# A change to a kernel

A Trainium2 kernel in raw Bass. Each change is traced through the code before it is run; then its result is given, and at the end why.

## The inputs

The reference program's inputs, by name, type and shape:

~~~text
x: float32 [12500, 256]
src: int32 [200000]
dst: int32 [200000]
L0_gnn_eps: float32 [1]
L0_gnn_W1: float32 [256, 512]
L0_gnn_b1: float32 [512]
L0_gnn_W2: float32 [512, 256]
L0_gnn_b2: float32 [256]
L0_gnn_gamma: float32 [256]
L0_gnn_beta: float32 [256]
L0_ffn_gate_w: float32 [256, 8]
L0_ffn_gate_b: float32 [8]
L0_ffn_w1: float32 [8, 256, 1024]
L0_ffn_b1: float32 [8, 1024]
L0_ffn_w2: float32 [8, 1024, 256]
L0_ffn_b2: float32 [8, 256]
~~~

## The kernel

This version passes the check below. Parts that the changes do not touch are left out, as marked.

~~~python
from contextlib import ExitStack
import numpy as np
import concourse.bass as bass
from concourse import mybir
ALU = mybir.AluOpType
ACT = mybir.ActivationFunctionType
AX = mybir.AxisListType
RMAX = bass.bass_isa.ReduceOp.max
F32 = mybir.dt.float32
F16 = mybir.dt.float16
I32 = mybir.dt.int32
U32 = mybir.dt.uint32
U8 = mybir.dt.uint8
P = 128
N = 12500
D = 256
NE = 200000
NX = 8
# ... lines 19 to 24 left out
QT = 4
# ... lines 26 to 36 left out
SLOTS = QN * -(-CAP // QN)
SG = SLOTS // QN
ROW = D + 12
# ... lines 40 to 58 left out
def wait_count(engine, sem, value, register, step=1):
    if isinstance(value, int):
        engine.wait_ge(sem, value)
    else:
        engine.wait_ge(sem, register)
# ... lines 64 to 68 left out
def at(q, n=1):
    return bass.ds(q * n, n)
def kernel_program(nc, x, src, dst, src_tail, dst_tail, eps, W1, b1, W2, b2, gamma, beta, gate_w, gate_b,
# ... lines 72 to 74 left out
    with ExitStack() as whole:
# ... lines 76 to 80 left out
        with ExitStack() as gnn:
# ... lines 82 to 84 left out
            src_all = hold("src_all", [P, EP], I32)
            dst_all = hold("dst_all", [P, EP], F32)
            ctl = hold("ctl", [P, NG + 1], I32)
# ... lines 88 to 101 left out
def stage_norm(nc, x, src, dst, src_tail, dst_tail, eps, W1, b1, W2, b2, gamma, beta, table,
               ident, onesf, epsc, nodes, src_all, dst_all, ctl, base, iota, W1s, W2s, b1s, b2s, gam, bet):
    with ExitStack() as ctx:
        def sb(name, shape, dt):
            return ctx.enter_context(nc.sbuf_tensor(name, shape, dt))
        def sem(name):
            return ctx.enter_context(nc.semaphore(name))
# ... lines 109 to 118 left out
        dsti = sb("n_dsti", [P, EP], I32)
# ... lines 120 to 122 left out
        blki = sb("n_blki", [P, 2, NG], I32)
        blks = sb("n_blks", [P, 2, NG], I32)
        sfx = sb("n_sfx", [P, 2, NG + 128], F32)
        sfi = sb("n_sfi", [P, NG], I32)
        sfs = sb("n_sfs", [P, NG], I32)
        packed = sb("n_packed", [P, 2, NG], F32)
        s_x = [sem(f"n_x{j}") for j in range(R5)]
        s_tab = [sem(f"n_tab{j}") for j in range(R5)]
        s_pad, s_src, s_dst, s_w, s_eps = sem("n_pad"), sem("n_src"), sem("n_dst"), sem("n_w"), sem("n_eps_in")
        s_self, s_epsc, s_const, s_id = sem("n_self"), sem("n_epsc"), sem("n_const"), sem("n_id")
        s_stat, s_var, s_std, s_rst, s_xn = sem("n_stat"), sem("n_var"), sem("n_std"), sem("n_rst"), sem("n_xn")
        s_hi, s_term, s_lo = sem("n_hi"), sem("n_term"), sem("n_lo")
        s_ext, s_all, s_rng = sem("n_ext_s"), sem("n_all"), sem("n_rng")
        with nc.Block() as block:
            @block.sync
            def _(sp):
# ... lines 139 to 152 left out
                sp.dma_start(epsb[:, :], eps.unsqueeze(0).broadcast_to((P, 1))).then_inc(s_eps, 16)
# ... lines 154 to 175 left out
            def _(pool):
# ... lines 177 to 190 left out
                def term(q, j, rnd):
                    wait_count(pool, s_xn, q + 1, normed)
                    nc.gpsimd.tensor_tensor(nodes[:, at(q), :].rearrange("p a b -> p (a b)"),
                                            xin[:, j, :, :].rearrange("p t d -> p (t d)"),
                                            selfs[:, 0:1].broadcast_to((P, QT * D)), ALU.mult).then_inc(s_term, 1)
# ... lines 196 to 231 left out
            def _(dve):
                dve.wait_ge(s_eps, 16)
                nc.vector.tensor_scalar(selfs[:, :], epsb[:, :], 1.0, 1.0 / X_SCALE, ALU.add,
                                        ALU.mult).then_inc(s_self, 1)
# ... lines 236 to 248 left out
                def norm(q, j, rnd):
                    dve.wait_ge(s_std, q + 1)
                    nc.vector.reciprocal(rsl[:, j, :], sd[:, j, :]).then_inc(s_rst, 1)
                    dve.wait_ge(s_rst, q * 2 + 1)
                    nc.vector.scalar_tensor_tensor(out=off[:, j, :], in0=mv[:, j, :, 0], scalar=-1.0,
                                                   in1=rsl[:, j, :], op0=ALU.mult, op1=ALU.mult).then_inc(s_rst, 1)
# ... lines 255 to 258 left out
                def ranges(q, j, rnd):
                    if not isinstance(q, int):
                        return
                    if q == 3:
# ... lines 263 to 269 left out
                        nc.vector.tensor_scalar(ext[:, 0, :], low_of[:, :], -1.0, None, ALU.mult).then_inc(s_ext, 1)
                    if q == NQ - R5:
# ... lines 272 to 277 left out
                        nc.vector.tensor_scalar(blki[:, 0, :], allx[:, 0, :], -1.0, None, ALU.mult).then_inc(s_rng, 1)
# ... lines 279 to 289 left out
                        then(nc.vector.tensor_scalar(packed[:, 0, :], blks[:, 1, :], 128.0, 128.0, ALU.mult, ALU.add))
                        then(nc.vector.scalar_tensor_tensor(out=packed[:, 1, :], in0=sfs[:, :], scalar=16384.0,
                                                            in1=packed[:, 0, :], op0=ALU.mult, op1=ALU.add))
                        nc.vector.tensor_tensor(ctl[:, 0:NG], packed[:, 1, :], blks[:, 0, :], ALU.add)
                walk(dve, [(stat, 0), (norm, 1), (low, 2), (ranges, 0)], NQ, R5)
def stage_edges(nc, table, buf, ident, nodes, src_all, dst_all, ctl, base, iota, stats, W1s, W2s, b1s, b2s):
    with ExitStack() as ctx:
        def sb(name, shape, dt):
            return ctx.enter_context(nc.sbuf_tensor(name, shape, dt))
        def psum(name, shape, dt):
            return ctx.enter_context(nc.psum_tensor(name, shape, dt))
        def sem(name):
            return ctx.enter_context(nc.semaphore(name))
# ... lines 303 to 306 left out
        idx = sb("e_idx", [P, RG, GT], I32)
# ... lines 308 to 315 left out
        s_flush = sem("e_flush")
        s_free, s_zero, s_zeroed = sem("e_free"), sem("e_zero_s"), sem("e_zeroed")
        s_idx = [sem(f"e_idx{h}") for h in range(2)]
        s_got = [sem(f"e_got{r}") for r in range(RG)]
        s_hot, s_sum, s_add = sem("e_hot_s"), sem("e_sum"), sem("e_add")
        s_hrow, s_turn, s_hT, s_up, s_mid, s_down, s_h2 = (
            sem("e_hrow_s"), sem("e_turn"), sem("e_hT_s"), sem("e_up_s"), sem("e_mid_s"), sem("e_down_s"),
            sem("e_h2"))
        blocks_of = nodes[:, :, :].rearrange("p q (t d) -> p (q t) d", d=D)
        with nc.Block() as block:
# ... lines 326 to 347 left out
            def _(pool):
# ... lines 349 to 351 left out
                with pool.Fori(0, NG // RG):
                    for r in range(RG):
# ... lines 354 to 358 left out
                        for t in range(GT):
                            pool.indirect_dma_start(
                                got[:, r, t, :], None, table,
                                bass.IndirectOffsetOnAxis(ap=idx[:, r, t:t + 1], axis=0)).then_inc(s_got[r], 16)
# ... lines 363 to 449 left out
            def _(dve):
# ... lines 451 to 467 left out
                def add_sums(back, b):
                    place = dve.snap(place_of(back))
                    row = blocks_of[:, b, :].rearrange("p a d -> p (a d)")
                    return nc.vector.scalar_tensor_tensor(out=row, in0=sums[:, place, 0:D], scalar=1.0 / X_SCALE,
                                                          in1=row, op0=ALU.mult, op1=ALU.add)
# ... lines 473 to 483 left out
                with dve.Fori(0, NG // RG) as it:
                    for r in range(RG):
# ... lines 486 to 489 left out
                        with dve.Fori(first, end) as number:
                            place = dve.snap(place_of(0))
                            b, before = block_no(number), block_no(older)
                            nc.vector.scalar_tensor_tensor(
                                out=hot[:, place, :, :],
                                in0=dst_all[:, at(it * RG + r, GT)].unsqueeze(2).broadcast_to((P, GT, P)),
                                scalar=base[:, b], in1=iota[:, :].unsqueeze(1).broadcast_to((P, GT, P)),
# ... lines 497 to 503 left out
                        with dve.If(dve.snap(done) < whole):
# ... lines 505 to 517 left out
                            with dve.Fori(done, whole) as number:
                                q = quad(number)
                                dve.wait_ge(s_turn, q + 1)
                                nc.vector.tensor_scalar(hrow[:, :, :].rearrange("p t d -> p (t d)"),
                                                        nodes[:, at(q), :].rearrange("p a b -> p (a b)"),
                                                        1.0, None, ALU.mult).then_inc(s_hrow, 1)
# ... lines 524 to 531 left out
def stage_route(nc, x, gate_w, gate_b, buf, out, ident, onesf, epsc, nodes, stats, gam, bet):
    with ExitStack() as ctx:
        def sb(name, shape, dt):
            return ctx.enter_context(nc.sbuf_tensor(name, shape, dt))
        def psum(name, shape, dt):
            return ctx.enter_context(nc.psum_tensor(name, shape, dt))
        def sem(name):
            return ctx.enter_context(nc.semaphore(name))
# ... lines 540 to 551 left out
        row = sb("r_row", [P, R5, QT, ROW], F32)
# ... lines 553 to 570 left out
        slots = sb("r_slots", [P, R5, QT], I32)
# ... lines 572 to 575 left out
        s_gw, s_const, s_tri, s_rows, s_bn = sem("r_gw_s"), sem("r_const"), sem("r_tri_s"), sem("r_rows"), sem("r_bn")
        s_bnsd = sem("r_bnsd")
        s_x = [sem(f"r_x{j}") for j in range(R5)]
        s_out = [sem(f"r_out{j}") for j in range(R5)]
        s_scat = [sem(f"r_scat{j}") for j in range(R5)]
        s_hbn, s_turn, s_x2, s_var, s_std, s_rstd, s_xn, s_back, s_xT, s_logit = (
            sem("r_hbn_s"), sem("r_turn"), sem("r_x2_s"), sem("r_var"), sem("r_std"), sem("r_rstd"), sem("r_xn_s"),
            sem("r_back_s"), sem("r_xT_s"), sem("r_logit_s"))
        s_stat, s_hotv, s_hot, s_count, s_slotv, s_slot, s_node = (
            sem("r_stat"), sem("r_hotv"), sem("r_hot_s"), sem("r_count_s"), sem("r_slotv"), sem("r_slot_s"),
            sem("r_node_s"))
        with nc.Block() as block:
            @block.sync
            def _(sp):
                sp.dma_start(gw[:, :, :], gate_w.rearrange("(k p) e -> p k e", p=P)).then_inc(s_gw, 16)
                sp.dma_start(gb[:, :], gate_b.unsqueeze(0).broadcast_to((P, NX))).then_inc(s_gw, 16)
# ... lines 592 to 600 left out
                def store(q, j, rnd):
                    sp.wait_ge(s_x2, q + 1)
                    if isinstance(q, int) and q == NQ - 1:
                        sp.dma_start(out[q * QN:q * QN + P, :], row[:, j, 0, 0:D]).then_inc(s_out[j], 16)
                        sp.dma_start(out[q * QN + P:N, :], row[0:N - q * QN - P, j, 1, 0:D]).then_inc(s_out[j], 16)
                    else:
                        sp.dma_start(out[at(q, QN), :].rearrange("(t p) d -> p t d", p=P),
                                     row[:, j, :, 0:D]).then_inc(s_out[j], 16)
# ... lines 609 to 612 left out
            def _(pool):
                ready = counter(pool, "r_ready", R5 + 1)
                nc.gpsimd.memset(row[:, :, :, D + 3:D + 4], 0.0).then_inc(s_rows, 1)
# ... lines 616 to 622 left out
                bound = pool.to_reg(NX * SLOTS - 1)
                def scatter(q, j, rnd):
                    wait_count(pool, s_slot, q + 1, ready)
                    for t in range(QT):
                        pool.indirect_dma_start(
                            buf, bass.IndirectOffsetOnAxis(ap=slots[:, j, t:t + 1], axis=0), row[:, j, t, :], None,
                            bounds_check=bound, oob_is_err=False).then_inc(s_scat[j], 16)
                pool.wait_ge(s_rows, 1)
                walk(pool, [(scatter, 0)], NQ, R5)
                for j in range(R5):
                    pool.wait_ge(s_scat[j], 16 * QT * (NQ // R5))
# ... lines 634 to 673 left out
            def _(act):
# ... lines 675 to 685 left out
                def rows(q, j, rnd):
# ... lines 687 to 689 left out
                    for t in range(QT):
                        ins = nc.scalar.activation(xn[:, t, :], row[:, j, t, 0:D], ACT.Identity,
                                                   bias=row[:, j, t, D + 1:D + 2], scale=row[:, j, t, D:D + 1])
# ... lines 693 to 703 left out
            def _(dve):
# ... lines 705 to 708 left out
                nc.vector.reciprocal(bnr[:, :], bns[:, :]).then_inc(s_node, 1)
                dve.wait_ge(s_node, 1)
                nc.vector.tensor_tensor(scale[:, :], bnr[:, :], gam[:, :], ALU.mult).then_inc(s_node, 1)
                dve.wait_ge(s_node, 2)
                nc.vector.tensor_tensor(ms[:, :], bnv[:, :, 0], scale[:, :], ALU.mult).then_inc(s_node, 1)
# ... lines 714 to 719 left out
                def add(q, j, rnd):
# ... lines 721 to 725 left out
                    if not (isinstance(rnd, int) and rnd == 0):
                        dve.wait_ge(s_out[j], rnd * 16)
                        dve.wait_ge(s_scat[j], rnd * (16 * QT))
                    nc.vector.tensor_tensor(row[:, j, :, 0:D], turned[:, :, :], xin[:, j, :, :],
                                            ALU.add).then_inc(s_x2, 1)
                    dve.wait_ge(s_x2, q + 1)
                    for t in range(QT):
                        ins = nc.vector.bn_stats(st[:, j, t, :], row[:, j, t, 0:D])
# ... lines 734 to 738 left out
                def norm(q, j, rnd):
                    dve.wait_ge(s_std, q + 1)
                    nc.vector.reciprocal(row[:, j, :, D], sd[:, j, :]).then_inc(s_rstd, 1)
                    dve.wait_ge(s_rstd, q * 2 + 1)
                    nc.vector.scalar_tensor_tensor(out=row[:, j, :, D + 1], in0=mv[:, j, :, 0], scalar=-1.0,
                                                   in1=row[:, j, :, D], op0=ALU.mult, op1=ALU.mult
                                                   ).then_inc(s_rstd, 1)
                def pick(q, j, rnd):
                    CH = 10
                    def then(k, ins):
                        ins.then_inc(s_hotv, 1)
                        dve.wait_ge(s_hotv, q * CH + k)
                    dve.wait_ge(s_logit, q + 1)
                    if not (isinstance(q, int) and q == 0):
                        dve.wait_ge(s_count, q)
                    then(1, nc.vector.tensor_tensor(lg[:, :, :], logit[:, :, :],
                                                    gb[:, :].unsqueeze(1).broadcast_to((P, QT, NX)), ALU.add))
                    then(2, nc.vector.tensor_reduce(mx[:, :], lg[:, :, :], AX.X, ALU.max))
                    then(3, nc.vector.tensor_tensor(row[:, j, :, D + 4:ROW], lg[:, :, :],
                                                    mx[:, :].unsqueeze(2).broadcast_to((P, QT, NX)), ALU.subtract))
                    then(4, nc.vector.scalar_tensor_tensor(
                        out=cand[:, :, :], in0=row[:, j, :, D + 4:ROW], scalar=0.0,
                        in1=rev[:, :].unsqueeze(1).broadcast_to((P, QT, NX)), op0=ALU.is_ge, op1=ALU.mult))
                    then(5, nc.vector.tensor_reduce(best[:, :], cand[:, :, :], AX.X, ALU.max))
                    nc.vector.tensor_tensor(hot[:, :, :], rev[:, :].unsqueeze(1).broadcast_to((P, QT, NX)),
                                            best[:, :].unsqueeze(2).broadcast_to((P, QT, NX)),
                                            ALU.is_equal).then_inc(s_hotv, 1)
                    then(7, nc.vector.tensor_copy(seen[:, 0, :], seen[:, QT, :]))
                    for t in range(QT - 1):
                        then(8 + t, nc.vector.tensor_tensor(seen[:, t + 1, :], seen[:, t, :], hot[:, t, :], ALU.add))
                    nc.vector.tensor_tensor(seen[:, QT, :], seen[:, QT - 1, :], hot[:, QT - 1, :],
                                            ALU.add).then_inc(s_hot, 1)
                def place(q, j, rnd):
                    CH = 7
                    def then(k, ins):
                        ins.then_inc(s_slotv, 1)
                        dve.wait_ge(s_slotv, q * CH + k)
                    dve.wait_ge(s_count, q + 1)
                    dve.wait_ge(s_hot, q + 1)
                    then(1, nc.vector.tensor_tensor(mine[:, :, :], count[:, :, :], hot[:, :, :], ALU.mult))
                    then(2, nc.vector.tensor_reduce(pos[:, :], mine[:, :, :], AX.X, ALU.add))
                    then(3, nc.vector.scalar_tensor_tensor(out=slot[:, :], in0=best[:, :], scalar=-float(SLOTS),
                                                           in1=pos[:, :], op0=ALU.mult, op1=ALU.add))
                    nc.vector.tensor_scalar(over[:, :], pos[:, :], float(CAP), SKIP, ALU.is_gt,
                                            ALU.mult).then_inc(s_slotv, 1)
                    then(5, nc.vector.tensor_scalar(pad[:, :], node1[:, at(q, QT)], float(N), SKIP, ALU.is_gt,
                                                    ALU.mult))
                    nc.vector.tensor_scalar(row[:, j, :, D + 2], node1[:, at(q, QT)], 1.0, None,
                                            ALU.mult).then_inc(s_slotv, 1)
                    then(7, nc.vector.scalar_tensor_tensor(out=slot2[:, :], in0=slot[:, :],
                                                           scalar=float(NX * SLOTS - 1), in1=over[:, :],
                                                           op0=ALU.add, op1=ALU.add))
                    nc.vector.tensor_tensor(slots[:, j, :], slot2[:, :], pad[:, :], ALU.add).then_inc(s_slot, 1)
                walk(dve, [(place, 4), (add, 1), (pick, 3), (norm, 1)], NQ, R5)
def stage_experts(nc, buf, w1, xb1, w2, xb2, out, ident):
    with ExitStack() as ctx:
        def sb(name, shape, dt):
            return ctx.enter_context(nc.sbuf_tensor(name, shape, dt))
        def psum(name, shape, dt):
            return ctx.enter_context(nc.psum_tensor(name, shape, dt))
        def sem(name):
            return ctx.enter_context(nc.semaphore(name))
        NS = NX * SG
        R8 = 2 * SG
        RR = 4
        RW = R8
        MB = 4
        w1f = sb("x_w1f", [P, DK, F], F32)
        w2f = sb("x_w2f", [P, FC, D], F32)
        b1f = sb("x_b1f", [P, FC], F32)
        w1h = sb("x_w1h", [P, 2, DK, F], F16)
        w1l = sb("x_w1l", [P, 2, DK, F], F16)
        w2h = sb("x_w2h", [P, 2, FC, D], F16)
        w2l = sb("x_w2l", [P, 2, FC, D], F16)
        b1s = sb("x_b1s", [P, 2, FC], F32)
        b2s = sb("x_b2s", [P, 2, D], F32)
        row = sb("x_row", [P, RW, QT, ROW], F32)
        xn = sb("x_xn", [P, QT, D], F32)
        xTh = sb("x_xTh", [P, 2, DK, QN], F16)
        xTl = sb("x_xTl", [P, 2, DK, QN], F16)
        midf = sb("x_midf", [P, MB, QN], F32)
        midh = sb("x_midh", [P, 2, FC, QN], F16)
# ... lines 821 to 829 stand in the diff
        dn1 = sb("x_dn1", [P, QT, D], F32)
        fine = sb("x_fine", [P, QT, D], I32)
        res = sb("x_res", [P, RR, QT, D], F32)
        first_row = sb("x_first_row", [1, NX, SG * QT], F32)
        taken = sb("x_taken", [1, NX, SG * QT], F32)
        tiles = sb("x_tiles", [1, NX // 2, 2], F32)
        words = sb("x_words", [1, NX // 2], I32)
        turned = psum("x_turned", [P, DK, QN], F32)
        up = psum("x_up", [P, MB, QN], F32)
        down = psum("x_down", [P, QT, D], F32)
        s_row = [sem(f"x_row{j}") for j in range(RW)]
        s_scat = [sem(f"x_scat{j}") for j in range(RR)]
        s_zero, s_first, s_tiles, s_w, s_whi, s_split = (
            sem("x_zero"), sem("x_first"), sem("x_tiles_s"), sem("x_w"), sem("x_whi"), sem("x_split"))
        s_xn, s_turn, s_xT, s_xlo, s_up, s_mid, s_mlo, s_down, s_exp, s_meta, s_yv, s_res = (
            sem("x_xn_s"), sem("x_turn"), sem("x_xT_s"), sem("x_xlo"), sem("x_up_s"), sem("x_mid_s"), sem("x_mlo"),
            sem("x_down_s"), sem("x_exp"), sem("x_meta"), sem("x_yv"), sem("x_res_s"))
        def expert(j, rnd):
            return rnd * 2 + j // SG
        def landed(j, rnd):
            return rnd * (R8 // RR) + j // RR + 1
        def tile_counts(engine):
            word = engine.alloc_register("round_word")
            engine.wait_ge(s_tiles, 3)
            def take(s, j, rnd):
                if j == 0:
                    engine.reg_mov(word, engine.value_load(words[0:1, at(rnd)], min_val=0, max_val=1023))
            def branch(own, j, work, skip, narrow=False):
                if j == 0:
                    engine.reg_mov(own, word)
                used = engine.snap(engine.snap(own) % 32) if j < SG else engine.snap(engine.snap(own) // 32)
                with engine.If(used > j % SG * QT):
                    if narrow:
                        with engine.If(used > j % SG * QT + QT // 2):
                            work(QT)
                        with engine.Else():
                            work(QT // 2)
                    else:
                        work()
                with engine.Else():
                    skip()
            return take, branch
        with nc.Block() as block:
            @block.sync
            def _(sp):
                def weights(s, j, rnd):
                    e = expert(j, rnd)
                    if j % SG or (isinstance(s, int) and e + 1 >= NX):
                        return
                    if isinstance(s, int) and e == 0:
                        sp.wait_ge(s_split, 1)
                    else:
                        sp.wait_ge(s_res, e * SG)
                    fetch(e + 1, (j // SG + 1) % 2)
                def fetch(e, h):
                    sp.dma_start(w1f[:, :, :], w1[at(e), :, :].rearrange("a (k p) f -> p (a k) f", p=P)).then_inc(s_w, 16)
                    sp.dma_start(w2f[:, :, :], w2[at(e), :, :].rearrange("a (k p) d -> p (a k) d", p=P)).then_inc(s_w, 16)
                    with nc.allow_non_contiguous_dma(reason="small vector"):
                        sp.dma_start(b1f[:, :], xb1[at(e), :].rearrange("a (c p) -> p (a c)", p=P)).then_inc(s_w, 16)
                    sp.dma_start(b2s[:, h, :], xb2[at(e), :].broadcast_to((P, D))).then_inc(s_w, 16)
                def load(s, j, rnd):
                    if not (isinstance(s, int) and s < RW):
                        sp.wait_ge(s_res, s - RW + 1)
                    sp.dma_start(row[:, j, :, :],
                                 buf[at(s, QN), :].rearrange("(t p) d -> p t d", p=P)).then_inc(s_row[j], 16)
                with nc.allow_non_contiguous_dma(reason="one word of the first slot of each tile"):
                    sp.dma_start(first_row[:, :, :], buf.rearrange("(e g n) d -> n e g d", g=SG * QT, n=P)[0:1, :, :, D + 2]
                                 ).then_inc(s_first, 16)
                fetch(0, 0)
                walk(sp, [(load, 0), (weights, 3)], NS, R8)
            @block.gpsimd
            def _(pool):
                take, branch = tile_counts(pool)
                lows = pool.alloc_register("lows_word")
                ready = counter(pool, "x_ready", R8 + 1 - 3)
                bound = pool.to_reg(N - 1)
                def low_hidden(s, j, rnd):
                    def work():
                        if not (isinstance(s, int) and s < 2):
                            pool.wait_ge(s_down, s - 1)
                        for c in range(FC):
                            pool.wait_ge(s_mid, s * FC + c + 1)
                            nc.gpsimd.tensor_tensor(midl[:, j % 2, c, :], midf[:, c % MB, :], midh[:, j % 2, c, :],
                                                    ALU.subtract).then_inc(s_mlo, 1)
                    def skip():
                        if not (isinstance(s, int) and s == 0):
                            pool.wait_ge(s_mlo, s * FC)
                        pool.sem_inc(s_mlo, FC)
                    branch(lows, j, work, skip)
                def scatter(s, j, rnd):
                    r = j % RR
# ... lines 921 to 927 stand in the diff
                for j in range(RR):
                    pool.wait_ge(s_scat[j], 16 * QT * (NS // RR))
            @block.tensor
            def _(pe):
                take, branch = tile_counts(pe)
                ups = pe.alloc_register("ups_word")
                downs = pe.alloc_register("downs_word")
                def turn(s, j, rnd):
                    pe.wait_ge(s_xn, s + 1)
                    if not (isinstance(s, int) and s == 0):
                        pe.wait_ge(s_xlo, s)
                    for k in range(DK):
                        for t in range(QT):
                            ins = nc.tensor.transpose(turned[:, k, t * P:(t + 1) * P],
                                                      xn[:, t, k * P:(k + 1) * P], ident[:, :])
                    ins.then_inc(s_turn, 1)
                def product_up(s, j, rnd):
                    h = j // SG
                    def work(tiles):
                        pe.wait_ge(s_split, expert(j, rnd) + 1)
                        pe.wait_ge(s_xlo, s + 1)
                        for c in range(FC):
                            cols = slice(c * P, (c + 1) * P)
                            if not (isinstance(s, int) and s == 0 and c < MB):
                                pe.wait_ge(s_mid, s * FC + c + 1 - MB)
                            passes = [(w, x, k) for k in range(DK) for w, x in ((w1h, xTh), (w1h, xTl), (w1l, xTh))]
                            for n, (w, x, k) in enumerate(passes):
                                ins = nc.tensor.matmul(up[:, c % MB, 0:tiles * P], w[:, h, k, cols],
                                                       x[:, j % 2, k, 0:tiles * P],
                                                       start=(n == 0), stop=(n == len(passes) - 1))
                            ins.then_inc(s_up, 1)
                    def skip():
                        if not (isinstance(s, int) and s == 0):
                            pe.wait_ge(s_up, s * FC)
                        pe.sem_inc(s_up, FC)
                    branch(ups, j, work, skip, narrow=True)
                def product_down(s, j, rnd):
                    h = j // SG
                    def work(tiles):
                        pe.wait_ge(s_mlo, s * FC + FC)
                        if not (isinstance(s, int) and s == 0):
                            pe.wait_ge(s_yv, s * 7 - 6)
                        for t in range(tiles):
                            rows = slice(t * P, (t + 1) * P)
                            passes = [(m, w, k) for k in range(FC)
                                      for m, w in ((midh, w2h), (midh, w2l), (midl, w2h))]
                            for n, (m, w, k) in enumerate(passes):
                                ins = nc.tensor.matmul(down[:, t, :], m[:, j % 2, k, rows], w[:, h, k, :],
                                                       start=(n == 0), stop=(n == len(passes) - 1))
                        ins.then_inc(s_down, 1)
                    def skip():
                        if not (isinstance(s, int) and s == 0):
                            pe.wait_ge(s_down, s)
                        pe.sem_inc(s_down, 1)
                    branch(downs, j, work, skip, narrow=True)
                walk(pe, [(take, 0), (turn, 0), (product_up, 1), (product_down, 2)], NS, R8)
            @block.scalar
            def _(act):
                take, branch = tile_counts(act)
                mids = act.alloc_register("mids_word")
                def columns(s, j, rnd):
                    act.wait_ge(s_turn, s + 1)
                    if not (isinstance(s, int) and s < 2):
                        act.wait_ge(s_up, s * FC - FC)
                    nc.scalar.activation(xTh[:, j % 2, :, :], turned[:, :, :], ACT.Identity,
                                         scale=X_SCALE).then_inc(s_xT, 1)
                def expo(s, j, rnd):
                    act.wait_ge(s_row[j], rnd * 16 + 16)
                    if not (isinstance(s, int) and s == 0):
                        act.wait_ge(s_meta, s * 3)
                    nc.scalar.activation(ex[:, :, :], row[:, j, :, D + 4:ROW], ACT.Exp).then_inc(s_exp, 1)
                def hidden(s, j, rnd):
                    h = j // SG
                    def work():
                        if not (isinstance(s, int) and s < 2):
                            act.wait_ge(s_down, s - 1)
                        act.wait_ge(s_split, expert(j, rnd) + 1)
                        for c in range(FC):
                            act.wait_ge(s_up, s * FC + c + 1)
                            if not (isinstance(s, int) and s == 0 and c < MB):
                                act.wait_ge(s_mlo, s * FC + c + 1 - MB)
                            for m in (midf[:, c % MB, :], midh[:, j % 2, c, :]):
                                ins = nc.scalar.activation(m, up[:, c % MB, :], ACT.Relu, bias=b1s[:, h, c:c + 1],
                                                           scale=MID_SCALE / (X_SCALE * W_SCALE))
                            ins.then_inc(s_mid, 1)
                    def skip():
                        if not (isinstance(s, int) and s == 0):
                            act.wait_ge(s_mid, s * FC)
                        act.sem_inc(s_mid, FC)
                    branch(mids, j, work, skip)
                def split(s, j, rnd):
                    e = expert(j, rnd) + 1
                    if j % SG or (isinstance(s, int) and e >= NX):
                        return
                    if not (isinstance(s, int) and e == 1):
                        act.wait_ge(s_down, (e - 1) * SG)
                    high_weights(e, (j // SG + 1) % 2)
                def high_weights(e, h):
                    act.wait_ge(s_w, e * 64 + 64)
                    nc.scalar.activation(w1h[:, h, :, :], w1f[:, :, :], ACT.Identity, scale=W_SCALE)
                    nc.scalar.activation(w2h[:, h, :, :], w2f[:, :, :], ACT.Identity, scale=W_SCALE
                                         ).then_inc(s_whi, 1)
                high_weights(0, 0)
                walk(act, [(take, 0), (expo, 0), (columns, 0), (hidden, 1), (split, 3)], NS, R8)
            @block.vector
            def _(dve):
                dve.wait_ge(s_first, 16)
                nc.vector.tensor_scalar(taken[:, :, :], first_row[:, :, :], 0.5, None, ALU.is_gt).then_inc(s_tiles, 1)
                dve.wait_ge(s_tiles, 1)
                nc.vector.tensor_reduce(tiles[:, :, :].rearrange("p a b -> p (a b)"), taken[:, :, :], AX.X,
                                        ALU.add).then_inc(s_tiles, 1)
                dve.wait_ge(s_tiles, 2)
                nc.vector.scalar_tensor_tensor(out=words[:, :], in0=tiles[:, :, 1], scalar=32.0, in1=tiles[:, :, 0],
                                               op0=ALU.mult, op1=ALU.add).then_inc(s_tiles, 1)
                take, branch = tile_counts(dve)
                ends = dve.alloc_register("ends_word")
                def norm(s, j, rnd):
                    dve.wait_ge(s_row[j], rnd * 16 + 16)
                    if not (isinstance(s, int) and s == 0):
                        dve.wait_ge(s_turn, s)
                    for t in range(QT):
                        ins = nc.vector.tensor_scalar(xn[:, t, :], row[:, j, t, 0:D], row[:, j, t, D:D + 1],
                                                      row[:, j, t, D + 1:D + 2], ALU.mult, ALU.add)
                    ins.then_inc(s_xn, 1)
                def split(s, j, rnd):
                    e = expert(j, rnd) + 1
                    if j % SG or (isinstance(s, int) and e >= NX):
                        return
                    low_weights(e, (j // SG + 1) % 2)
                def low_weights(e, h):
                    dve.wait_ge(s_whi, e + 1)
                    nc.vector.tensor_scalar(b1s[:, h, :], b1f[:, :], MID_SCALE, None, ALU.mult)
                    nc.vector.scalar_tensor_tensor(out=w1l[:, h, :, :], in0=w1f[:, :, :], scalar=W_SCALE,
                                                   in1=w1h[:, h, :, :], op0=ALU.mult, op1=ALU.subtract)
                    nc.vector.scalar_tensor_tensor(out=w2l[:, h, :, :], in0=w2f[:, :, :], scalar=W_SCALE,
                                                   in1=w2h[:, h, :, :], op0=ALU.mult, op1=ALU.subtract
                                                   ).then_inc(s_split, 1)
                def low_columns(s, j, rnd):
                    dve.wait_ge(s_xT, s + 1)
                    nc.vector.scalar_tensor_tensor(out=xTl[:, j % 2, :, :], in0=turned[:, :, :], scalar=X_SCALE,
                                                   in1=xTh[:, j % 2, :, :], op0=ALU.mult, op1=ALU.subtract
# ... lines 1069 to 1082 stand in the diff
                    r = j % RR
                    def then(k, ins):
                        ins.then_inc(s_yv, 1)
                        dve.wait_ge(s_yv, s * 7 + k)
                    def work():
                        dve.wait_ge(s_down, s + 1)
                        dve.wait_ge(s_w, expert(j, rnd) * 64 + 64)
                        then(1, nc.vector.scalar_tensor_tensor(
# ... lines 1091 to 1103 stand in the diff
                        if not isinstance(s, int):
                            dve.reg_add(guard_seen, guard_seen, 7)
                        if not (isinstance(s, int) and s == 0):
                            dve.wait_ge(s_yv, s * 7)
                            dve.wait_ge(s_res, s)
                        dve.sem_inc(s_yv, 7)
                        dve.sem_inc(s_res, 1)
                    branch(ends, j, work, skip)
                low_weights(0, 0)
                dve.wait_ge(s_zero, 1)
                walk(dve, [(take, 0), (norm, 0), (meta, 0), (split, 4), (finish, 3), (low_columns, 0)], NS, R8)
def kernel(x, src, dst, L0_gnn_eps, L0_gnn_W1, L0_gnn_b1, L0_gnn_W2, L0_gnn_b2, L0_gnn_gamma, L0_gnn_beta,
           L0_ffn_gate_w, L0_ffn_gate_b, L0_ffn_w1, L0_ffn_b1, L0_ffn_w2, L0_ffn_b2):
    import concourse.bacc as bacc
    from concourse.bass_utils import run_bass_kernel_spmd
    def edge_tiles(a):
        a = np.asarray(a)
        return np.ascontiguousarray(a[:EFULL * P].reshape(EFULL, P).T), np.ascontiguousarray(a[EFULL * P:, None])
    src_full, src_tail = edge_tiles(src)
    dst_full, dst_tail = edge_tiles(dst)
    arrays = {
        "x": x, "src": src_full, "dst": dst_full, "src_tail": src_tail, "dst_tail": dst_tail, "eps": L0_gnn_eps,
        "W1": L0_gnn_W1, "b1": L0_gnn_b1, "W2": L0_gnn_W2, "b2": L0_gnn_b2, "gamma": L0_gnn_gamma,
        "beta": L0_gnn_beta, "gate_w": L0_ffn_gate_w, "gate_b": L0_ffn_gate_b, "w1": L0_ffn_w1, "xb1": L0_ffn_b1,
        "w2": L0_ffn_w2, "xb2": L0_ffn_b2,
    }
    nc = bacc.Bacc("TRN2", target_bir_lowering=False, num_devices=1)
    ins, aps = {}, {}
    for name, a in arrays.items():
        a = np.ascontiguousarray(a)
        ins[f"in_{name}"] = a
        aps[name] = nc.dram_tensor(f"in_{name}", a.shape, mybir.dt.from_np(a.dtype), kind="ExternalInput").ap()
    out = nc.dram_tensor("out", (N, D), F32, kind="ExternalOutput").ap()
    kernel_program(nc, out=out, **aps)
    return run_bass_kernel_spmd(nc, [ins], core_ids=[0]).results[0]["out"]
~~~

## The check

Each version is built for the chip and then run in the instruction-level simulator with its race detector on. The run must end, and the outputs must be finite and agree with the reference within bounds. A version can fail by a data race, a semaphore race, a deadlock, NaN or inf, wrong values, a read of memory that it has not written, or a refusal by the build. The simulator fills memory that was never written with NaN and refuses most reads of bytes that still belong to an earlier tile. The race detector takes semaphore waits and drains, with what follows from them, as order. Queue order serves between TensorE's matmuls and transposes, except in the row-tile case below; on another engine it does not order a compute instruction's write after an earlier compute instruction's read, whatever the distance. It also counts as data races, when nothing orders them, two engines on one PSUM bank and 32-partition quadrant, reads included; two matmuls from different row tiles of one tiling mode into one bank and quadrant; and two Pool instructions in which different Q7 cores both read or both write the same 16 partitions, the cores being counted from each operand's start partition. A wait on an engine's compute instruction covers its earlier compute instructions. Most reads of SBUF or PSUM bytes last written under another tensor's name are refused, padding included.

## Change 1, to the kernel above

~~~diff
--- before.py
+++ after.py
@@ -821,9 +821,9 @@
         midl = sb("x_midl", [P, 2, FC, QN], F16)
         ex = sb("x_ex", [P, QT, NX], F32)
         tot = sb("x_tot", [P, QT], F32)
-        prob = sb("x_prob", [P, RR, QT], F32)
+        prob = sb("x_prob", [P, RW, QT], F32)
         gone = sb("x_gone", [P, QT], F32)
-        nodei = sb("x_nodei", [P, RR, QT], I32)
+        nodei = sb("x_nodei", [P, RW, QT], I32)
         yb = sb("x_yb", [P, QT, D], F32)
         y = sb("x_y", [P, QT, D], F32)
         up1 = sb("x_up1", [P, QT, D], F32)
@@ -921,7 +921,7 @@
                     wait_count(pool, s_res, s + 1, ready)
                     for t in range(QT):
                         pool.indirect_dma_start(
-                            out, bass.IndirectOffsetOnAxis(ap=nodei[:, r, t:t + 1], axis=0),
+                            out, bass.IndirectOffsetOnAxis(ap=nodei[:, j, t:t + 1], axis=0),
                             res[:, r, t, :], None, bounds_check=bound, oob_is_err=False).then_inc(s_scat[r], 16)
                 nc.gpsimd.memset(res[:, :, :, :], 0.0).then_inc(s_zero, 1)
                 walk(pool, [(take, 0), (low_hidden, 1), (scatter, 3)], NS, R8)
@@ -1069,14 +1069,12 @@
                                                    ).then_inc(s_xlo, 1)
                 def meta(s, j, rnd):
                     dve.wait_ge(s_exp, s + 1)
-                    if not (isinstance(s, int) and s < RR):
-                        dve.wait_ge(s_scat[j % RR], (landed(j, rnd) - 1) * (16 * QT))
                     nc.vector.tensor_reduce(tot[:, :], ex[:, :, :], AX.X, ALU.add).then_inc(s_meta, 1)
                     nc.vector.tensor_scalar(gone[:, :], row[:, j, :, D + 2], 0.5, SKIP, ALU.is_lt,
                                             ALU.mult).then_inc(s_meta, 1)
                     dve.wait_ge(s_meta, s * 3 + 2)
-                    nc.vector.reciprocal(prob[:, j % RR, :], tot[:, :])
-                    nc.vector.scalar_tensor_tensor(out=nodei[:, j % RR, :], in0=row[:, j, :, D + 2], scalar=-1.0,
+                    nc.vector.reciprocal(prob[:, j, :], tot[:, :])
+                    nc.vector.scalar_tensor_tensor(out=nodei[:, j, :], in0=row[:, j, :, D + 2], scalar=-1.0,
                                                    in1=gone[:, :], op0=ALU.add, op1=ALU.add).then_inc(s_meta, 1)
                 guard_seen = counter(dve, "x_guard_seen", (R8 - 3) * 7 + 6)
                 def finish(s, j, rnd):
@@ -1091,13 +1089,15 @@
                             out=yb[:, :, :], in0=down[:, :, :], scalar=1.0 / (MID_SCALE * W_SCALE),
                             in1=b2s[:, j // SG, :].unsqueeze(1).broadcast_to((P, QT, D)), op0=ALU.mult, op1=ALU.add))
                         then(2, nc.vector.tensor_tensor(y[:, :, :], yb[:, :, :],
-                                                        prob[:, r, :].unsqueeze(2).broadcast_to((P, QT, D)), ALU.mult))
+                                                        prob[:, j, :].unsqueeze(2).broadcast_to((P, QT, D)), ALU.mult))
                         nc.vector.tensor_scalar(up1[:, :, :], y[:, :, :], 0.0, 1e4, ALU.is_gt, ALU.mult).then_inc(s_yv, 1)
                         nc.vector.tensor_scalar(dn1[:, :, :], y[:, :, :], 0.0, -1e4, ALU.is_lt, ALU.mult).then_inc(s_yv, 1)
                         then(5, nc.vector.tensor_scalar(fine[:, :, :], y[:, :, :], 0.0, 0.0, ALU.mult, ALU.is_equal))
                         nc.vector.tensor_tensor(up1[:, :, :], up1[:, :, :], dn1[:, :, :], ALU.add).then_inc(s_yv, 1)
                         wait_count(dve, s_yv, s * 7 + 6, guard_seen, 7)
                         then(7, nc.vector.copy_predicated(up1[:, :, :], fine[:, :, :], y[:, :, :]))
+                        if not (isinstance(s, int) and s < RR):
+                            dve.wait_ge(s_scat[r], (landed(j, rnd) - 1) * (16 * QT))
                         nc.vector.tensor_tensor(res[:, r, :, :], up1[:, :, :], row[:, j, :, 0:D],
                                                 ALU.add).then_inc(s_res, 1)
                     def skip():
~~~

### Trace

1. The hunks in order.
 - Hunk 1: `prob` and `nodei` grow from `RR` to `RW` slots of `QT` words.
 - Hunk 2: the output scatter takes its offsets from `nodei[:, j, ...]`; its data stay in `res[:, r, ...]`, its semaphore stays `s_scat[r]`.
 - Hunk 3: `meta` loses its wait on `s_scat[j % RR]` and writes `prob[:, j]` and `nodei[:, j]`.
 - Hunk 4: `finish.work` reads `prob[:, j]` and gains the wait on `s_scat[r]` just before the write of `res[:, r]`. `skip` gains nothing.

2. Sizes. `RW = R8 = 2 * SG` and `RR = 4`. The line defining `CAP` is left out. `landed` uses `R8 // RR`, and the last Pool wait uses `NS // RR`; the slot scheme repeats only if R8 is a multiple of 4, so SG is even. The packing by 32 bounds `SG * QT` below 32, so SG is at most 7. With 12500 nodes over 8 experts, 1562.5 each on average, SG = 4 is the likely value: R8 = 8, NS = 32, 4 rounds. The growth is 2 × 4 slots × 4 words × 4 bytes = 128 bytes per partition, too small to matter. Slot j runs 0..7, within `RW`. The slices keep the shapes `[P, QT]` and `[P, 1]`, so the operands stay legal.

3. First write of the new slots. Is `nodei[:, 5]` written before its scatter reads it? `meta(5)` runs in either branch, because it is a stage of its own in `walk`. `scatter(5)` waits for `s_res` at 6, raised by `finish(5)` three steps later. Between them `meta(6)` waits for `s_exp` at 7, which ACT raises only after `act.wait_ge(s_meta, 18)`; that count includes the last increment of `meta(5)`. `nodei[:, 5]` is therefore written before that scatter. For `prob[:, 5]`, the reciprocal precedes the counted instruction on the same engine, and that wait covers it.

4. `prob` reuse. `meta(s)` at s = 13 writes `prob[:, 5]`, last read by `finish(5)` in `then(2, ...)`. That call waits for `s_yv` at 5·7+2 in the same branch before DVE goes on. If `finish(5)` took `skip`, nothing read the slot. This closes.

5. Moved wait and `res`. Does `finish(s)` wait for the right scatters? For s = 8, j = 0, rnd = 1: `landed` = 1·2 + 0 + 1 = 3, so the value is 2·64 = 128, which is scatters 0 and 4 of ring 0. For s = 31, j = 7, rnd = 3: landed = 6+1+1 = 8, so the value is 448, seven scatters (3, 7, ..., 27). Each is every scatter issued so far on that semaphore, since `scatter(s)` itself needs `s_res` at s+1. No partial mix of two DMAs can satisfy the wait.

6. Could the moved wait hang? `finish(8)` waits for `scatter(4)`, which needs `s_res` at 5 (`finish(4)`, four steps earlier on DVE). Pool reaches `scatter(4)` at its step 7, after `low_hidden(6)`, which needs `s_mid` for tile 6 and `s_down` at 5. None of these depends on `finish(8)`. No cycle arises.

7. `res` in a skipped tile. `skip` writes no `res`, so `scatter(s)` reads what an earlier tile or the memset left. Two scatters of one ring may now be in flight, both only reading `res`. The next `work` on that ring waits for the total of both. `res` is safe.

8. `nodei` reuse. The old `meta(s)` waited in every case for `s_scat[j % RR]`, covering `scatter(s-4)`, the previous reader of its slot. Now `meta(s)` overwrites a slot whose last reader is `scatter(s-8)`. `meta` has no `s_scat` wait. Does one stand earlier on DVE? The walk is `(take, 0), (norm, 0), (meta, 0), (split, 4), (finish, 3), (low_columns, 0)`, so `finish(s-4)` precedes `meta(s)`. If it took `work`, it waited for all scatters of its ring before s-4, including s-8. Example: `meta(15)` writes `nodei[:, 7]`; `finish(11)` with j = 3, rnd = 1 has landed = 3 and waits `s_scat[3]` for 128, which is scatters 3 and 7. For the `work` branch this closes.

9. The `skip` branch of `finish(11)`. It waits for `s_yv` at 77 and `s_res` at 11, both raised by DVE itself, then increments both. No `s_scat` wait remains. Can another DVE wait supply the completion of `scatter(7)`? Only scatters of the same ring count on `s_scat[3]`. `finish(10)` waits on `s_scat[2]`, for scatters 2 and 6. `finish(7)` waits for `scatter(3)` only. `s_row[7]` belongs to a load that waits for `s_res`, not `s_scat`. `s_exp`, `s_turn` and `s_xT` lead to ACT and PE, neither of which waits on `s_scat`.

10. Could Pool's later instructions stand in? PE's `product_down(10)` waits for `s_mlo` from `low_hidden(10)` at Pool step 11, after `scatter(7)` was issued at step 10. That shows the DMA was issued. The Trainium skill's page on DMA gives the completion semaphore as the ordering a kernel author has, with the full increment needed. The DMA instruction carries `nodei` as its offset operand, and its only completion signal is `s_scat[r]`. Whether the detector credits the offset read to Pool at descriptor generation is not settled by the printed lines; if it did, the chain through `s_mlo` could order it. That is the remaining doubt.

11. Is `skip` taken where it matters? The condition is `used > j % SG * QT`. With SG = 4, the fourth group of an expert is skipped when it has at most 12 used tiles, or 1536 nodes. The average is 1562.5, so an expert slightly below average, with at most 1536 nodes, skips it. The exposed cases are s-4 = 7, 11, ..., 27, the last groups of experts 1 to 6. All six escaping would need a close to perfectly balanced gate. With SG = 6 the slot distance is 12; both `finish(s-4)` and `finish(s-8)` would have to skip, but more tail groups would be empty.

12. Values. In time, `scatter(7)` has many steps before `meta(15)`, so its offsets are very probably already consumed. Empty tiles still give offsets beyond `bound` through `gone`, so nothing extra is written to `out`. Wrong values are unlikely; an unordered write is what remains.

13. Weighing. The `res` ring, the counts and the new slots close. The riskiest access is the `meta(s)` write of `nodei[:, j]` against the offset read of `scatter(s-8)`. Its ordering depends on `finish(s-4)` taking the branch that now holds the only wait. On a skipped tail tile nothing printed waits for that DMA. The forecast is a data race on `nodei`, held back mainly by the doubt over how the offset read is credited.

Verdict before the run: it fails with a data race (chance of passing: 33 in 100).

### Result

The version failed with a data race.

~~~text
RaceCondition: Single-core race (core 0)
WRITE(x_nodei) without proper synchronization with prior op READ(x_nodei) that updates x_scat3 to 16, but this WRITE only waited on x_scat3 >= 0.
Prior Instruction I-5357 :  PL DMACopy wait:S[x_res_s]>=4 out=[dt.float32@out_set:[[256, 12500], [1, 256]]] in=[dt.float32@x_res_set+3072:[[4096, 128], [1, 256]], dt.int32@x_nodei_set+12:[[32, 128], [1, 1]], R[Pool_val_12499_5168]] queue=qPoolDynamic mode=Copy oob_is_err=False cce_op=AluOpType.bypass single_packet=False ant_dge_precooked=False  update:S[x_scat3]+=16
Current Instruction I-16121 : DVE TensorScalarPtr out=[dt.int32@x_nodei_set+12:[[32, 128], [1, 4]]] in=[dt.float32@x_row_set+3474:[[8576, 128], [268, 4]], -1, dt.float32@x_gone_set:[[4, 128], [1, 4]]] op0=AluOpType.add reverse0=False op1=AluOpType.add reverse1=False apply_transpose=False is_tensor_scalar_addr=False is_scalar_tensor_tensor=True is_tensor_tensor_scan=False negate_second_output=False  update:S[x_meta]++1
~~~

## Trying a fix

Step 9 found it, one group earlier: `x_nodei_set+12`, like `x_row_set+3474`, is slot 3, so `meta(11)` overwrites offsets of `scatter(3)` (`x_res_s` >= 4, `x_scat3` to 16) after `finish(7)` skipped. `skip` needs the ring wait before `s_res`; in `meta`, `scatter(7)` could race that wait.

~~~diff
--- before.py
+++ after.py
@@ -1107,4 +1107,6 @@
                             dve.wait_ge(s_yv, s * 7)
                             dve.wait_ge(s_res, s)
+                        if not (isinstance(s, int) and s < RR):
+                            dve.wait_ge(s_scat[r], (landed(j, rnd) - 1) * (16 * QT))
                         dve.sem_inc(s_yv, 7)
                         dve.sem_inc(s_res, 1)
~~~

With the wait in both branches, `finish(s-4)` covers `scatter(s-8)` before `meta(s)` writes its slot. The wait counts every scatter yet issued on that ring, and the next one needs the later `s_res` increment, so no uncounted increment races. `scatter(s-4)` does not depend on `finish(s)`, so no deadlock is expected. The remaining risks are register pressure inside the `Else` and a hidden second fault; both look small. Chance of passing: 90 in 100.

The patched version passed the check.

The pass shows that the wait in `skip` orders the reused `nodei` slots under the checker; the patched version was not run on a chip. It cures the fault and keeps the larger slots. It gives up the overlap of two scatters of one ring at a skipped tile. Hoisting the wait above `finish`'s branch would also order them. "one group earlier" is wrong: `finish(7)` is four tiles, or one expert, before step 9's example. The try's remark on `meta` holds only for a wait that counts `scatter(3)` alone; the wait that the change removed from `meta(11)` counted `scatter(7)` too, so `scatter(7)` could not race it.

## Why change 1 failed

The checker counts a scatter's read of its offsets as part of the DMA that raises `s_scat`, as the message shows. After `finish(7)` skipped, DVE had waited neither for that DMA nor for anything ordered after it. The Trainium skill names the completion semaphore as the ordering to use for DMAs. The original kernel's unconditional wait in `meta` covered the slot's previous scatter. Whether a chip would misread offsets this late is unclear: when the offsets are consumed is not settled, and no chip run is shown.

The trace in hindsight. Steps 8 and 9 decided it: `meta` reuses a `nodei` slot eight tiles later, and the only wait that could cover the reuse is in the `work` branch. The message shows the first case in step 11's list. That list is not complete: any skipped tile from 4 to 27 is exposed, so an earlier group of an expert with few nodes is exposed too. One remark in step 11 is too strong: for all six cases to escape, only experts 1 to 6 must each exceed 1536 nodes, and experts 0 and 7 may take fewer, so no near-perfect balance is needed.

Steps 2 and 11 inferred SG = 4 because the `CAP` line is left out; the message's row of 32 words confirms it. Step 10's doubt is settled for the checker: the offset read belongs to the DMACopy that updates `x_scat3`. Step 12's timing remark is a guess, and its use of `SKIP` rests on a left-out line. The stage order rests on `walk`, whose body is left out. The patched version leaves step 8's argument for `work` as it was and makes it hold for `skip` too.

To carry over. When a wait moves from an unconditional stage into one branch, list every buffer it protected, here the scatter's offsets as well as its data, and check each reuse along the branch without the wait.
